# A change to a kernel

A Trainium2 kernel in raw Bass. Each change is traced through the code before it is run; then its result is given, and at the end why.

## The inputs

From the reference program:

~~~python
kernel_name = 'mk_perceiver_d1_seqx_r8_b6b185'
~~~

The reference program's inputs, by name, type and shape:

~~~text
x: float32 [16, 32, 512]
ctx_4096: float32 [16, 512, 512]
L0_xattn_W_lin1: float32 [64, 256]
L0_xattn_b_lin1: float32 [64]
L0_xattn_W_lin2: float32 [64, 256]
L0_xattn_b_lin2: float32 [64]
L0_xattn_W_conv1: float32 [32, 64]
L0_xattn_W_conv2: float32 [64, 64]
L0_xattn_W_conv3: float32 [32, 128]
L0_attn_norm_w: float32 [512]
L0_attn_in_proj_w: float32 [18560, 512]
L0_attn_conv_w: float32 [10240, 4]
L0_attn_conv_b: float32 [10240]
L0_attn_dt_bias: float32 [128]
L0_attn_A_log: float32 [128]
L0_attn_Dp: float32 [128]
L0_attn_gnorm_w: float32 [8192]
L0_attn_out_proj_w: float32 [512, 8192]
L0_ffn_w1q: float32 [1376, 128]
L0_ffn_a1: float32 [2, 512]
L0_ffn_b1: float32 [1376, 2]
L0_ffn_w3q: float32 [1376, 128]
L0_ffn_a3: float32 [2, 512]
L0_ffn_b3: float32 [1376, 2]
L0_ffn_w2q: float32 [512, 344]
L0_ffn_a2: float32 [2, 1376]
L0_ffn_b2: float32 [512, 2]
~~~

## The kernel

This version passes the check below. Parts that the changes do not touch are left out, as marked.

~~~python
from contextlib import ExitStack
import concourse.bass as bass
from concourse import mybir
F32 = mybir.dt.float32
F16 = mybir.dt.float16
I32 = mybir.dt.int32
ALU = mybir.AluOpType
ACT = mybir.ActivationFunctionType
X = mybir.AxisListType.X
B, S, D = 16, 32, 512
N = D
C = S
NT = N // 128
M = 4
K = 10
HALF = K // 2
BITS = 10
LEAD = HALF
PTS = 3
SUBS = 15
GROUPS = 12
GP = PTS * SUBS
PADN = GP * GROUPS
NSUB = (N - LEAD) // PTS + 2
GC = 32 * SUBS
RES = 3
RUNS = (0, 0, LEAD), (LEAD + 1, LEAD, N)
EXT = (LEAD + 1) * K + N + HALF - 1
EPS = 1e-5
SLOPE = 0.2
HEADS, HD, GR, NST, TAPS = 128, 64, 8, 128, 4
INNER = HEADS * HD
TOK = B * S
TT = TOK // 128
DT = D // 128
CT_ = INNER // 128
TPG = CT_ // GR
# ... lines 38 to 45 left out
        def _(sp):
            for s in semaphores:
                sp.sem_clear(s)
def chain(eng, sem):
    count = [0]
    def link(ins):
        count[0] += 1
        ins.then_inc(sem, 1)
# ... lines 54 to 60 stand in the diff
        used = []
        def sem(name):
# ... lines 63 to 69 stand in the diff
        rstd = sb("rstd", [128, 4])
        rtmp = sb("rtmp", [128, 4])
        co = sb("co", [48, N])
# ... lines 73 to 79 left out
        A = sb("A", [128, 4, 3, P64], I32)
# ... lines 81 to 93 left out
        eff = sb("eff", [128, 2, 2, C, M])
        both = sb("both", [128, 2, C])
        coarse = sb("high_w", [128, 2, C], F16)
# ... lines 97 to 101 left out
        q_out = sem("q_out")
        q_in = sem("q_in")
        q_ready = sem("q_ready")
        var_ready = sem("var_ready")
# ... lines 106 to 108 left out
        stored = sem("stored")
        keys_stored = sem("keys_stored")
        w_in = sem("w_in")
# ... lines 112 to 116 left out
        block = ctx.enter_context(nc.Block())
# ... lines 118 to 144 left out
        def _(pe):
# ... lines 146 to 154 left out
            for l, W in enumerate(weights):
                O = W["O"]
# ... lines 157 to 162 left out
        def _(act):
            for l in range(2):
                act.dma_start(lin[:, l, :], io["lin" + str(l + 1)]).then_inc(w_in, 16)
                act.dma_start(convT[:, l, :], io["convT" + str(l + 1)]).then_inc(w_in, 16)
                act.dma_start(blin[:, l:l + 1], io["blin" + str(l + 1)]).then_inc(w_in, 16)
            act.dma_start(ident[:, :], io["ident"]).then_inc(w_in, 16)
            for m in range(M):
                for tile, side, at in ((mv_key, 0, 32 * m + 2), (st_key, 1, 32 * m)):
                    act.dma_start(tile[at:at + 2, :, :, 0:N].rearrange("r h b n -> r (h b) n"), io["units"][side])\
                        .then_inc(keys_in, 16)
            act.wait_ge(var_ready, 1)
            nc.scalar.activation(sd[:, :], mv[:, :, 1], ACT.Sqrt).then_inc(sd_ready, 1)
            act.wait_ge(keys_stored, 16)
            for m in (2, 3):
                load_keys(act, m)
        @block.vector
        def _(dve):
# ... lines 180 to 183 left out
            dh, dl, sh, sl, t0, t1 = (sc[:, i:i + 1] for i in range(6, 12))
# ... lines 185 to 265 left out
            for part, row, unit in ((0, 0, 32.0), (1, 2, 1.0 / 32.0), (2, 1, 1.0)):
                v.tensor_scalar(p16[:, :, row, :], pf[:, part, :, :], unit, None, ALU.mult).then_inc(keys_ready, 1)
            link(v.memset(eff[:, :, 0, :, :].rearrange("p l c m -> p l (c m)"), 0.0))
            for l, W in enumerate(weights):
                dve.wait_ge(folded, l + 1)
                link(v.tensor_copy(W["bias"][:, :], pw[:, l, 1, 0:1]))
                link(v.tensor_reduce(W["amax"][:, :], pw[:, l, 0, 0:C + 128], X, ALU.max, apply_absolute_value=True))
                link(v.tensor_scalar(W["amax"][:, :], W["amax"][:, :], 1e-30, None, ALU.max))
# ... lines 274 to 281 stand in the diff
                O = W["O"]
                dve.wait_ge(turned, l + 1)
                link(v.tensor_copy(W["center"][:, 0:O], pw[:, l, 2, 0:O]))
                split16(v, link, W["neigh_hi"][:, 0:O], W["neigh_lo"][:, 0:O], pw[:, l, 3, 0:O])
def ranks(nc, io, scratch, rank, mv_key, st_key, keys_in):
    with ExitStack() as ctx:
        def sb(name, shape, dt=F32):
            return ctx.enter_context(nc.sbuf_tensor(name, shape, dt))
        used = []
        def sem(name):
            used.append(ctx.enter_context(nc.semaphore(name)))
            return used[-1]
# ... lines 294 to 303 left out
        block = ctx.enter_context(nc.Block())
# ... lines 305 to 323 left out
        def _(dve):
            v = nc.vector
            with dve.Fori(0, B) as b:
                for t in range(NT):
                    for m in (1, 3):
                        dve.wait_ge(compared, b * (M * NT) + (t * M + m + 1))
                        dve.wait_ge(counted, b * (2 * NT) + (2 * t + m // 2 + 1))
                        v.tensor_scalar(less[:, (2 * t + m // 2) % 4, :], diff[:, t % 2, m, :], 0.0, 0.0, ALU.is_lt,
                                        ALU.add, accum_out=rank[:, bass.ds(b + m * B, 1), t]).then_inc(counted, 1)
            dve.wait_ge(signed, B * 2 * NT + 4)
            v.tensor_scalar(rank[:, :, :].rearrange("p (a c) t -> p a c t", a=2)[:, :, 0:B, :], tally[:, :, :, :],
                            -0.5, (N - 1) / 2.0, ALU.mult, ALU.add).then_inc(scaled, 1)
        @block.scalar
        def _(act):
            with act.Fori(0, B) as b:
                for t in range(NT):
                    for m in (0, 2):
                        act.wait_ge(compared, b * (M * NT) + (t * M + m + 1))
                        act.wait_ge(signed, b * (2 * NT) + (2 * t + m // 2 + 1))
                        nc.scalar.activation(sign[:, (2 * t + m // 2) % 4, :], diff[:, t % 2, m, :], ACT.Sign,
                                             accum_out=tally[:, m // 2, bass.ds(b, 1), t]).then_inc(signed, 1)
def inverse_root(v, link, out, var, root, tmp):
    link(v.reciprocal(out, root))
    link(v.tensor_tensor(tmp, out, out, ALU.mult))
    link(v.tensor_tensor(tmp, tmp, var, ALU.mult))
    link(v.tensor_scalar(tmp, tmp, -0.5, 1.5, ALU.mult, ALU.add))
    return link(v.tensor_tensor(out, out, tmp, ALU.mult))
# ... lines 351 to 353 left out
def steps(eng, step, T, U):
    for s in list(range(U)):
        step(s % U, lambda lag, s=s: (s - lag, (s - lag) // U) if 0 <= s - lag < T else None)
    with eng.Fori(1, T // U) as i:
        for k in range(U):
# ... lines 359 to 365 stand in the diff
        used = []
        def sem(name):
            used.append(ctx.enter_context(nc.semaphore(name + "_gw" + layer)))
            return used[-1]
# ... lines 370 to 373 left out
        fb = sb("fb", [32, 2, N])
# ... lines 375 to 382 left out
        cen16 = sb("cen16", [128, 4, PADN], F16)
        QT = sb("QT", [128, 4, GROUPS, GC], F16)
# ... lines 385 to 389 left out
        f_in = [sem("f_in0"), sem("f_in1")]
# ... lines 391 to 400 left out
        q_v = sem("q_v")
        q_out = [sem(f"q_out{k}") for k in range(4)]
# ... lines 403 to 409 stand in the diff
            first = tile[:, k, at:at + 1]
            return bass.AP(first.tensor, first.offset, [first.ap[0]] + [list(d) for d in dims])
        @block.sync
        def _(sp):
            sp.dma_start(ident[:, :], io["ident"][0:32, 0:32]).then_inc(const_in, 16)
            sp.dma_start(rep[:, :], io["rep"]).then_inc(const_in, 16)
# ... lines 416 to 435 stand in the diff
        @block.gpsimd
        def _(pool):
            nc.gpsimd.memset(cen[:, :, :], 0.0).then_inc(zeroed, 1)
            nc.gpsimd.memset(cen16[:, :, :], 0.0).then_inc(zeroed, 1)
            nc.gpsimd.memset(QT[:, :, :, :].bitcast(F32), 0.0).then_inc(zeroed, 1)
            pool.wait_ge(zeroed, 3)
            for k in range(4):
                pool.sem_inc(q_out[k], QO)
        @block.vector
        def _(dve):
            v = nc.vector
            v.memset(unit[:, :], 1.0).then_inc(rank_turned, 1)
            v.tensor_scalar(minus_rank[:, :, :], rank[:, :, :], -1.0, None, ALU.mult).then_inc(rank_turned, 1)
# ... lines 449 to 514 left out
        def _(act):
# ... lines 516 to 520 left out
            def distance(b, j):
                mt = HOT + j
                nc.scalar.activation(apart[:, j % 3, :], place[:, :], ACT.Abs,
                                     bias=minus_rank[:, bass.ds(b + perm[mt // NT] * B, 1), mt % NT])\
                    .then_inc(apart_ready, 1)
            def hots(b, h, j0, j1):
                if j0 == 0:
                    distance(b, 0)
                for j in range(j0, j1):
# ... lines 530 to 533 left out
                    nc.scalar.activation(onehot[:, h, HOT + j, :], apart[:, j % 3, :], ACT.Relu, scale=-1.0,
                                         bias=unit[:, :]).then_inc(late_hot, 1)
# ... lines 536 to 559 left out
def window_attention(nc, io, scratch, layer, O, W, hmax, stat):
    T = B * GROUPS
    SL = 128 // O
    U = RV = 8
    NQ = 8
    ND = 4
# ... lines 566 to 570 left out
    with ExitStack() as ctx:
        def sb(name, shape, dt=F32):
            return ctx.enter_context(nc.sbuf_tensor(name + layer, shape, dt))
# ... lines 574 to 576 left out
        def sem(name):
            used.append(ctx.enter_context(nc.semaphore(name + "_wa" + layer)))
            return used[-1]
# ... lines 580 to 583 left out
        CT = sb("CT", [128, RV, GP], F16)
# ... lines 585 to 590 left out
        A = sb("Ap", [128, ND, GC])
# ... lines 592 to 596 left out
        pH = ps("pH", [128, 2, 512])
        const_in = sem("const_in")
# ... lines 599 to 604 stand in the diff
        scores_out = sem("scores_out")
        shifted = sem("shifted")
# ... lines 607 to 619 left out
        block = ctx.enter_context(nc.Block())
# ... lines 621 to 631 left out
        def valid(tile):
            return tile.rearrange("p (s x) -> p s x", x=32)[:, :, 0:PTS * K]
# ... lines 634 to 639 stand in the diff
                if at(0) and k % 2 == 0:
                    t, _ = at(0)
# ... lines 642 to 649 left out
                    sp.dma_start(QM[:, kq:kq + 2, 0, :], src).then_inc(q_in[kq // 2], 16)
                if at(4) and k % 2 == 0:
# ... lines 652 to 658 stand in the diff
            pe.sem_inc(projected, NQ)
            pe.sem_inc(mixed, RV // SL)
            pe.wait_ge(const_in, 32)
            def scores(k, at):
                if at(0):
                    t, r = at(0)
                    p, kq = k % 2, k % NQ
# ... lines 666 to 716 left out
        def _(dve):
# ... lines 718 to 729 left out
            def step(k, at):
# ... lines 731 to 735 left out
                if at(3):
                    (t, _), p = at(3), (k - 3) % ND
                    dve.wait_ge(exped, t + 1 + ND)
                    v.tensor_reduce(Z[:, p, :], valid(E[:, p, :]), X, ALU.add).then_inc(summed, 1)
                if at(4):
                    (t, r), k5 = at(4), (k - 4) % U
                    dve.wait_ge(probs, t + 1 + ND)
                    dve.wait_ge(mixed, pack(r, k5) + (RV - NA) // SL + 1)
                    v.transpose(AT[:, k5 % NA, :], A[:, k5 % ND, :]).then_inc(turned, 1)
# ... lines 745 to 748 left out
                if at(6) and (k - 6) % SL == SL - 1:
# ... lines 750 to 753 left out
                    v.tensor_reduce(hmax[:, bass.ds(q * GP, GP)],
                                    Hs[:, p, :].rearrange("p (n j) -> p n j", j=K), X, ALU.max).then_inc(hmax_done, 1)
# ... lines 756 to 761 stand in the diff
            pool.sem_inc(shifted, ND)
            pool.wait_ge(a_zeroed, 1)
            pool.sem_inc(probs, ND)
            def step(k, at):
                if at(1):
# ... lines 767 to 769 left out
                    nc.gpsimd.tensor_tensor(valid(Dm[:, p, :]), valid(Sc[:, p, :]),
                                            mx[:, p, :].unsqueeze(2).to_broadcast([128, SUBS, PTS * K]),
                                            ALU.subtract).then_inc(shifted, 1)
# ... lines 773 to 781 left out
        def _(act):
# ... lines 783 to 787 left out
            def step(k, at):
# ... lines 789 to 799 left out
                if at(6) and (k - 6) % SL == SL - 1:
# ... lines 801 to 803 left out
                    act.wait_ge(mixed, q + 1 + RV // SL)
                    act.wait_ge(hmax_done, q + 1)
                    nc.scalar.activation(Hs[:, p, :].rearrange("p (s x) -> p s x", x=PTS * K), rows, ACT.Copy,
                                         accum_out=stat[:, 0, bass.ds(q, 1)]).then_inc(copied, 1)
                if at(2):
# ... lines 809 to 811 left out
                    nc.scalar.activation(valid(E[:, p, :]), valid(Dm[:, p, :]), ACT.Exp, scale=32.0 ** -0.5).then_inc(exped, 1)
                if at(6) and (k - 6) % SL == SL - 1:
                    (_, r), k6 = at(6), (k - 6) % U
                    q, p = pack(r, k6), k6 // SL % 2
                    act.wait_ge(copied, q + 3)
                    act.wait_ge(squared, q + 1)
# ... lines 818 to 826 stand in the diff
        used = []
# ... lines 828 to 893 stand in the diff
        used = []
# ... lines 895 to 904 stand in the diff
        rstd = sb("rstd_j", [128, TT])
        var = sb("var_j", [128, TT])
# ... lines 907 to 955 stand in the diff
                link(v.bn_aggr(mv[:, q, :], st[:, q, :]))
            v.tensor_scalar(var[:, :], mv[:, :, 1], EPS, None, ALU.add).then_inc(var_ready, 1)
            dve.wait_ge(root_ready, 1)
# ... lines 959 to 972 stand in the diff
            W.update(amax=sb("amax" + layer, [128, 1]), bias=sb("bias" + layer, [128, 1]), O=O)
            weights.append(W)
# ... lines 975 to 996 stand in the diff
        link(v.bn_aggr(mv[:, t, :], st[:, t, :]))
    root, rstd, rtmp = (tmp[:, i, :] for i in range(3))
    act_sqrt(v.tensor_scalar(mv[:, :, 1], mv[:, :, 1], EPS, None, ALU.add))
# ... lines 1000 to 1003 left out
def mamba_prepare(nc, io, scratch, P):
    with ExitStack() as ctx:
        def sb(name, shape, dt=F32):
            return ctx.enter_context(nc.sbuf_tensor(name, shape, dt))
        used = []
        def sem(name):
            used.append(ctx.enter_context(nc.semaphore(name)))
            return used[-1]
# ... lines 1012 to 1018 stand in the diff
        mv = sb("mv_p", [128, TT, 2])
        tmp = sb("tmp_p", [128, 3, TT])
# ... lines 1021 to 1025 left out
        sp_ = sb("sp", [128, 6, TOK])
        dta = sb("dta", [128, 2, TOK])
        atok = sb("atok", [128, TT, HEADS])
        R = sb("R_p", [128, 2, HEADS, S])
# ... lines 1030 to 1036 stand in the diff
        xin_ready = sem("xin_ready")
        squares = sem("squares_p")
# ... lines 1039 to 1053 left out
        v_chain = sem("v_chain_p")
        ctx.callback(clear, nc, used)
# ... lines 1056 to 1062 stand in the diff
                sp.dma_start(dst, src).then_inc(w_in, 16)
        @block.scalar
        def _(act):
            act.wait_ge(var_ready, 1)
            nc.scalar.activation(tmp[:, 0, :], mv[:, :, 1], ACT.Sqrt).then_inc(root_ready, 1)
# ... lines 1068 to 1072 left out
            nc.scalar.activation(ms[:, 1, :], ms[:, 0, :], ACT.Sqrt).then_inc(ms_root, 1)
            act.wait_ge(w_in, 112)
            nc.scalar.activation(aneg[:, :], hp[:, 1:2], ACT.Exp)
            act.wait_ge(z_ready, 1)
            nc.scalar.activation(sp_[:, 2, :], sp_[:, 1, :], ACT.Exp, scale=-1.0).then_inc(exp_ready, 1)
            act.wait_ge(one_ready, 1)
            nc.scalar.activation(sp_[:, 4, :], sp_[:, 3, :], ACT.Ln).then_inc(ln_ready, 1)
            for n in range(TT * 8):
                q, c = n // 8, n % 8
                act.wait_ge(seg_ready, n + 1)
                nc.scalar.activation(P["decay"][:, q, 16 * c:16 * c + 16, :].rearrange("p h i -> p (h i)"),
                                     pz[:, n % 2, :], ACT.Exp).then_inc(decay_ready, 1)
        @block.vector
# ... lines 1086 to 1092 stand in the diff
            row_norm(nc, v, link, act_sqrt, x1, xin, st, mv, tmp)
            v.tensor_tensor(P["acc"][:, :, :], x1[:, :, :], xin[:, :, :], ALU.add).then_inc(xin_ready, 1)
            dve.wait_ge(squares, 1)
            v.tensor_scalar(ms[:, 0, :], ms[:, 0, :], 1.0 / D, EPS, ALU.mult, ALU.add).then_inc(ms_ready, 1)
# ... lines 1097 to 1101 left out
            dve.wait_ge(w_in, 112)
            for d in range(DT):
                dve.wait_ge(turned, d + 1)
                v.tensor_scalar(P["hT"][:, d, :], pt[:, d, :], nw[:, d:d + 1], None, ALU.mult).then_inc(hT_ready, 1)
# ... lines 1106 to 1163 left out
def mamba_states(nc, io, scratch, P):
    with ExitStack() as ctx:
        def sb(name, shape, dt=F32):
            return ctx.enter_context(nc.sbuf_tensor(name, shape, dt))
        used = []
        def sem(name):
            used.append(ctx.enter_context(nc.semaphore(name)))
            return used[-1]
        NB = 2 * GR
        W = sb("W_s", [128, 2, DT, 128])
# ... lines 1174 to 1179 left out
        c_in = sem("c_in_s")
        w_in = [sem("w_in_s0"), sem("w_in_s1")]
# ... lines 1182 to 1189 left out
        block = ctx.enter_context(nc.Block())
        @block.sync
        def _(sp):
            sp.dma_start(causal[:, :], io["causal"]).then_inc(c_in, 16)
            def step(k, at):
                if at(0):
                    t, r = at(0)
                    sp.wait_ge(projected, t + 1)
                    sp.dma_start(W[:, k, :, :], io["in_proj"][bass.ds(t + 2 * CT_, 1), :, :, :]
                                 .rearrange("a p d o -> (a p) d o")).then_inc(w_in[k], 16)
            steps(sp, step, NB, 2)
# ... lines 1201 to 1222 left out
        def _(act):
            act.wait_ge(zeroed, 1)
            act.sem_inc(padded, 2)
            act.sem_inc(silued, 2)
            def step(k, at):
                if at(0):
                    t, r = at(0)
                    act.wait_ge(projected, t + 3)
                    act.wait_ge(conved, t * TAPS + TAPS)
                    nc.scalar.activation(XP[:, k, :, TAPS - 1:], pp[:, k, :].rearrange("p (b s) -> p b s", b=B),
                                         ACT.Copy).then_inc(padded, 1)
                if at(1):
                    (t, r), k = at(1), 1 - k
                    act.wait_ge(conved, t * TAPS + 3 * TAPS)
                    nc.scalar.activation(BC[:, bass.ds(t, 1), :].rearrange("p a t -> p (a t)"),
                                         cv[:, k, :, :].rearrange("p b s -> p (b s)"), ACT.Silu).then_inc(silued, 1)
            steps(act, step, NB, 2)
# ... lines 1240 to 1258 left out
def mamba_mix(nc, io, scratch, P):
    T, U = CT_, TPG
    LATE = TAPS - 1
    with ExitStack() as ctx:
        def sb(name, shape, dt=F32):
            return ctx.enter_context(nc.sbuf_tensor(name, shape, dt))
# ... lines 1265 to 1267 left out
        def sem(name):
            used.append(ctx.enter_context(nc.semaphore(name)))
            return used[-1]
# ... lines 1271 to 1316 left out
        y_ready = sem("y_ready_m")
# ... lines 1318 to 1333 left out
        block = ctx.enter_context(nc.Block())
# ... lines 1335 to 1423 left out
        def _(act):
# ... lines 1425 to 1432 left out
            def step(k, at):
# ... lines 1434 to 1438 left out
                if at(3):
# ... lines 1440 to 1442 left out
                    nc.scalar.activation(Wo16[:, k3 % 2, 0, :], Wo[:, k3 % 2, :], ACT.Copy,
                                         scale=2.0 ** 10).then_inc(wo_high, 1)
# ... lines 1445 to 1529 left out
                        v.scalar_tensor_tensor(P["acc"][:, q, :], pO[:, q, :], rms[:, 2, q:q + 1], P["acc"][:, q, :],
                                               ALU.mult, ALU.add).then_inc(folded, 1)
# ... lines 1532 to 1594 left out
def feed_forward(nc, io, scratch, P, out):
    with ExitStack() as ctx:
        def sb(name, shape, dt=F32):
            return ctx.enter_context(nc.sbuf_tensor(name, shape, dt))
        used = []
        def sem(name):
            used.append(ctx.enter_context(nc.semaphore(name)))
            return used[-1]
# ... lines 1603 to 1621 left out
        mv = sb("mv_f", [128, TT, 2])
        tmp = sb("tmp_f", [128, 3, TT])
# ... lines 1624 to 1640 left out
        w_in = sem("w_in_f")
# ... lines 1642 to 1644 left out
        var_ready = sem("var_ready_f")
        root_ready = sem("root_ready_f")
# ... lines 1647 to 1673 left out
        stored = sem("stored_f")
        v_chain = sem("v_chain_f")
        ctx.callback(clear, nc, used)
        block = ctx.enter_context(nc.Block())
# ... lines 1678 to 1680 left out
        def _(sp):
            sp.dma_start(ident[:, :], io["ident"]).then_inc(i_in, 16)
            sp.dma_start(w13[:, 0, :], io["w1"]).then_inc(w_in, 16)
            sp.dma_start(w13[:, 1, :], io["w3"]).then_inc(w_in, 16)
            sp.dma_start(a13[:, :, :], io["a13"]).then_inc(a_in, 16)
            sp.dma_start(rows[:, :], io["rows"]).then_inc(b_in, 16)
            sp.dma_start(b13[:, :], io["b13"]).then_inc(b_in, 16)
            sp.dma_start(a2[:, :, :], io["a2"]).then_inc(w2_in, 16)
            sp.dma_start(w2[:, :, :], io["w2"]).then_inc(w2_in, 16)
            sp.dma_start(b2[:, :], io["b2"]).then_inc(w2_in, 16)
            for q in range(TT):
                sp.wait_ge(res_ready, q + 1)
                sp.dma_start(out.rearrange("b s d -> (b s) d")[q * 128:(q + 1) * 128, :], res[:, q, :])\
                    .then_inc(stored, 16)
            sp.wait_ge(stored, 16 * TT)
# ... lines 1696 to 1786 left out
        def _(pool):
            for n in range(HT):
                if n % 4:
                    pool.wait_ge(u_ready, n + 1)
                    if n % 4 == 1:
                        pool.wait_ge(u_high, n)
                        pool.wait_ge(u_split, n)
                    else:
                        pool.wait_ge(uf_ready, 3 * (n // 4) + n % 4 - 1)
                    nc.gpsimd.tensor_tensor(uf[:, n // 4, :], uf[:, n // 4, :], u[:, n % 2, :], ALU.add)\
                        .then_inc(uf_ready, 1)
        @block.tensor
        def _(pe):
# ... lines 1800 to 1843 left out
            for q in range(TT):
                po = (pg if q < 2 else pu)[:, q % 2, :]
                for r in range(FR):
                    for a, b in ((0, 0), (0, 1), (1, 0)):
                        nc.tensor.matmul(po, uf16[:, a, r, q * 128:(q + 1) * 128], W2[:, b, r, :],
# ... lines 1849 to 1859 stand in the diff
            P["hT"] = msb("hT", [128, DT, TOK])
            P["dt"] = msb("dt_tok", [128, TT, HEADS])
# ... lines 1862 to 1868 left out
def constants():
# ... lines 1870 to 1881 left out
    batch, tok = np.arange(128) // S, np.arange(128)
    same = batch[:, None] == batch[None, :]
# ... lines 1884 to 1891 stand in the diff
    c["maskL"] = np.array([[1024.0 * (i % 32 // K == n) for i in range(128)] for n in range(PTS)], np.float16)
    c["maskR"] = np.tile(np.array([-1024.0 * (x // K != n) for n in range(PTS)], np.float16), (1, SUBS))
    return c
def kernel(**inputs):
# ... lines 1896 to 1900 left out
    arrays = {
# ... lines 1902 to 1904 left out
    for n in "12":
        arrays["lin" + n] = a["L0_xattn_W_lin" + n]
# ... lines 1907 to 1913 stand in the diff
    arrays["norm_w"] = a["L0_attn_norm_w"].reshape(DT, 128).T
    arrays["head_par"] = np.stack([a["L0_attn_dt_bias"], a["L0_attn_A_log"]], 1)
# ... lines 1916 to 1934 left out
    arrays = {k: np.ascontiguousarray(v) for k, v in arrays.items()}
    io = {k: nc.dram_tensor("in_" + k, v.shape, mybir.dt.from_np(v.dtype), kind="ExternalInput").ap()
          for k, v in arrays.items()}
    out = nc.dram_tensor("out_0_dram", (B, S, D), F32, kind="ExternalOutput").ap()
    def dram(name, shape, dt=F32):
# ... lines 1940 to 1947 stand in the diff
~~~

## The check

Each version is built for the chip and then run in the instruction-level simulator with its race detector on. The run must end, and the outputs must be finite and agree with the reference within bounds. A version can fail by a data race, a semaphore race, a deadlock, NaN or inf, wrong values, a read of memory that it has not written, or a refusal by the build. The simulator fills memory that was never written with NaN and refuses most reads of bytes that still belong to an earlier tile.

## Change 1, to the kernel above

~~~diff
--- before.py
+++ after.py
@@ -54,7 +54,7 @@
         eng.wait_ge(sem, count[0])
         return ins
     return link
-def norm_and_keys(nc, io, scratch, mv_key, st_key, keys_in, weights):
+def norm_and_keys(nc, io, scratch, mv_key, st_key, keys_in, weights, latn):
     with ExitStack() as ctx:
         def sb(name, shape, dt=F32):
             return ctx.enter_context(nc.sbuf_tensor(name, shape, dt))
@@ -63,7 +63,6 @@
             used.append(ctx.enter_context(nc.semaphore(name)))
             return used[-1]
         lat = sb("lat", [128, 4, D])
-        latn = sb("latn", [128, 4, D])
         bst = sb("bst", [128, 4, 6])
         mv = sb("mv", [128, 4, 2])
         sd = sb("sd", [128, 4])
@@ -274,8 +273,9 @@
                 link(v.reciprocal(inv[:, l:l + 1], W["amax"][:, :]))
                 link(v.tensor_scalar(both[:, l, :], pw[:, l, 0, 0:C], inv[:, l:l + 1], None, ALU.mult))
                 link(v.tensor_copy(coarse[:, l, :], both[:, l, :]))
-                link(v.tensor_copy(eff[:, l, 0, :, 0], coarse[:, l, :]))
-                link(v.tensor_tensor(eff[:, l, 0, :, 1], both[:, l, :], coarse[:, l, :], ALU.subtract))
+                copies = eff[:, l, 0, :, :].rearrange("p c m -> p (c m)")
+                link(v.tensor_copy(copies[:, 0:C], coarse[:, l, :]))
+                link(v.tensor_tensor(copies[:, C:2 * C], both[:, l, :], coarse[:, l, :], ALU.subtract))
                 v.tensor_scalar(eff[:, l, 1, :, :].rearrange("p c m -> p (c m)"), pw[:, l, 0, C:C + 128],
                                 inv[:, l:l + 1], None, ALU.mult).then_inc(scaled, 1)
             for l, W in enumerate(weights):
@@ -359,7 +359,7 @@
             step(k, lambda lag, k=k: (i * U + (k - lag), i + (k - lag) // U))
     for s in range(T, T + U):
         step(s % U, lambda lag, s=s: (s - lag, (s - lag) // U) if 0 <= s - lag < T else None)
-def gather_windows(nc, io, scratch, layer, feats, runs, perm, rank):
+def gather_windows(nc, io, scratch, layer, O, feats, runs, perm, rank):
     with ExitStack() as ctx:
         def sb(name, shape, dt=F32):
             return ctx.enter_context(nc.sbuf_tensor(name + layer, shape, dt))
@@ -403,7 +403,8 @@
         QV = PTS + 1
         HOT = 10
         LATE = M * NT - HOT
-        QO = 16 * 2 * M
+        SL = 128 // O
+        QO = 16 * (M + 2)
         ctx.callback(clear, nc, used)
         block = ctx.enter_context(nc.Block())
         def rows(tile, k, at, *dims):
@@ -416,20 +417,24 @@
             sp.dma_start(place[:, :], io["place"]).then_inc(const_in, 16)
             def step(k, at):
                 if at(0):
-                    b, _ = at(0)
+                    b, i = at(0)
                     sp.wait_ge(f_used, b + 1)
                     for s0, n0, n1 in runs:
-                        sp.dma_start(fb[:, k % 2, n0:n1], feats[:, bass.ds(b, 1), s0:s0 + n1 - n0]
+                        sp.dma_start(fb[:, k % 2, n0:n1], feats[k * C:(k + 1) * C, bass.ds(i, 1), s0:s0 + n1 - n0]
                                      .rearrange("c b n -> c (b n)")).then_inc(f_in[k % 2], 16)
                 if at(3):
-                    (b, _), k = at(3), (k - 3) % 4
+                    (b, r), k = at(3), (k - 3) % 4
                     sp.wait_ge(q_v, b * QV + 5 * QV)
-                    q16, c16 = (scratch[n][:, bass.ds(b * GROUPS, GROUPS), :].rearrange("(c m) g x -> m c (g x)", m=M)
-                                for n in ("q16", "c16"))
+                    q16 = scratch["q16"].rearrange("(c m) (a g s) x -> m s c a g x", m=M, g=GROUPS, s=SL)
+                    c16 = scratch["c16"].rearrange("(m c) (a g s) x -> m s c a g x", m=2, g=GROUPS, s=SL)
+                    a = bass.ds(r * (4 // SL) + k // SL, 1)
                     for m in range(M):
-                        sp.dma_start(q16[m], QT[m * C:(m + 1) * C, k, :, :].rearrange("p g x -> p (g x)"))\
+                        sp.dma_start(q16[m, k % SL][:, a, :, :].rearrange("c a g x -> c (a g) x"),
+                                     QT[m * C:(m + 1) * C, k, :, :]).then_inc(q_out[k], 16)
+                    for m in range(2):
+                        sp.dma_start(c16[m, k % SL][:, a, :, :].rearrange("c a g x -> c (a g) x"),
+                                     cen16[m * C:(m + 1) * C, k, :].rearrange("p (g x) -> p g x", g=GROUPS))\
                             .then_inc(q_out[k], 16)
-                        sp.dma_start(c16[m], cen16[m * C:(m + 1) * C, k, :]).then_inc(q_out[k], 16)
             steps(sp, step, B, 4)
             for k in range(4):
                 sp.wait_ge(q_out[k], QO * (B // 4) + QO)
@@ -599,6 +604,7 @@
         mask_zeroed = sem("mask_zeroed")
         zeroed = [sem(f"zeroed{k}") for k in range(NQ // 2)]
         a_zeroed = sem("a_zeroed")
+        ct_zeroed = sem("ct_zeroed")
         wide_ready = sem("wide_ready")
         q_in = [sem(f"q_in{k}") for k in range(NQ // 2)]
         c_in = [sem(f"c_in{k}") for k in range(RV // 2)]
@@ -634,6 +640,7 @@
         @block.sync
         def _(sp):
             sp.wait_ge(mask_zeroed, 2)
+            sp.wait_ge(ct_zeroed, 1)
             sp.dma_start(maskL[0:PTS, :], io["maskL"]).then_inc(const_in, 16)
             sp.dma_start(maskR[0:PTS, :], io["maskR"]).then_inc(const_in, 16)
             def step(k, at):
@@ -652,7 +659,7 @@
                     (t, r), k = at(4), (k - 4) % U
                     sp.wait_ge(mixed, pack(r, k + 1) + 1)
                     k = k % RV
-                    sp.dma_start(CT[:, k:k + 2, :], scratch["c16"][:, bass.ds(t, 2), :]).then_inc(c_in[k // 2], 16)
+                    sp.dma_start(CT[0:2 * C, k:k + 2, :], scratch["c16"][:, bass.ds(t, 2), :]).then_inc(c_in[k // 2], 16)
             steps(sp, step, T, U)
         @block.tensor
         def _(pe):
@@ -756,6 +763,7 @@
             steps(dve, step, T, U)
         @block.gpsimd
         def _(pool):
+            nc.gpsimd.memset(CT[:, :, :], 0.0).then_inc(ct_zeroed, 1)
             for k in range(2, NQ, 4):
                 nc.gpsimd.memset(QX[:, k:k + 2, :, :, :].rearrange("p k w h x -> p (k w h x)").bitcast(F32), 0.0).then_inc(zeroed[k // 2], 1)
             nc.gpsimd.memset(A[:, :, :], 0.0).then_inc(a_zeroed, 1)
@@ -818,9 +826,22 @@
                     nc.scalar.activation(junk[:, p, :], Hs[:, p, :], ACT.Square,
                                          accum_out=stat[:, 1, bass.ds(q, 1)]).then_inc(squared, 1)
             steps(act, step, T, U)
-def instance_norm(nc, io, scratch, layer, O, W, hmax, stat, dst):
-    SL = 128 // O
-    PK = GROUPS // SL
+def instance_scales(v, link, dve, A, W, stat, part, mean, var, root, scale, shift, tmp, var_ready, root_ready):
+    amax, bias = W["amax"][:, :], W["bias"][:, :]
+    link(v.tensor_reduce(part[:, :, :], stat[:, :, :].rearrange("p a (b g) -> p a b g", g=GROUPS), X, ALU.add))
+    link(v.tensor_scalar(part[:, :, :], part[:, :, :], 1.0 / (N * K), None, ALU.mult))
+    link(v.tensor_tensor(tmp[:, :], part[:, 0, :], part[:, 0, :], ALU.mult))
+    link(v.tensor_tensor(var[:, :], part[:, 1, :], tmp[:, :], ALU.subtract))
+    link(v.tensor_scalar(var[:, :], var[:, :], 0.0, amax, ALU.max, ALU.mult))
+    v.tensor_scalar(var[:, :], var[:, :], amax, EPS, ALU.mult, ALU.add).then_inc(var_ready, 1)
+    link(v.tensor_scalar(mean[:, :], part[:, 0, :], amax, bias, ALU.mult, ALU.add))
+    link(v.tensor_scalar(mean[:, :], mean[:, :], -1.0, bias, ALU.mult, ALU.add))
+    dve.wait_ge(root_ready, 1)
+    inverse_root(v, link, scale[:, :], var[:, :], root[:, :], tmp[:, :])
+    link(v.tensor_tensor(shift[:, :], mean[:, :], scale[:, :], ALU.mult))
+    return link(v.tensor_scalar(scale[:, :], scale[:, :], amax, None, ALU.mult))
+def instance_norm(nc, scratch, layer, O, W, hmax, stat):
+    A = B * O // 128
     with ExitStack() as ctx:
         def sb(name, shape, dt=F32):
             return ctx.enter_context(nc.sbuf_tensor(name + layer, shape, dt))
@@ -828,66 +849,49 @@
         def sem(name):
             used.append(ctx.enter_context(nc.semaphore(name + "_in" + layer)))
             return used[-1]
-        merge = sb("merge", [128, 128])
-        part = sb("part", [128, 2, B])
-        tot = sb("tot", [128, 2, B])
-        mean = sb("mean", [128, B])
-        var = sb("var", [128, B])
-        root = sb("root", [128, B])
-        rstd = sb("rstd_i", [128, B])
-        tmp = sb("tmp_i", [128, B])
-        pm = ctx.enter_context(nc.psum_tensor("pm" + layer, [128, 512], F32))
-        merge_in = sem("merge_in")
-        part_ready = sem("part_ready")
-        merged = sem("merged")
+        part = sb("part", [128, 2, A])
+        mean = sb("mean", [128, A])
+        var = sb("var", [128, A])
+        root = sb("root", [128, A])
+        scale = sb("scale_i", [128, A])
+        shift = sb("shift_i", [128, A])
+        tmp = sb("tmp_i", [128, A])
         var_ready = sem("var_ready_i")
         root_ready = sem("root_ready_i")
+        scale_ready = sem("scale_ready")
+        y_scaled = sem("y_scaled")
         y_ready = sem("y_ready")
         stored = sem("stored_i")
         v_chain = sem("v_chain_i")
         ctx.callback(clear, nc, used)
         block = ctx.enter_context(nc.Block())
-        @block.tensor
-        def _(pe):
-            pe.wait_ge(merge_in, 16)
-            pe.wait_ge(part_ready, 1)
-            nc.tensor.matmul(pm[:, 0:2 * B], merge[:, :], part[:, :, :].rearrange("p a b -> p (a b)"),
-                             start=True, stop=True).then_inc(merged, 1)
         @block.scalar
         def _(act):
             act.wait_ge(var_ready, 1)
             nc.scalar.activation(root[:, :], var[:, :], ACT.Sqrt).then_inc(root_ready, 1)
+            act.wait_ge(scale_ready, 1)
+            for a in range(A):
+                y = hmax[:, a * PADN:(a + 1) * PADN]
+                nc.scalar.activation(y, y, ACT.Identity, scale=scale[:, a:a + 1], bias=shift[:, a:a + 1])\
+                    .then_inc(y_scaled, 1)
         @block.vector
         def _(dve):
             v = nc.vector
             link = chain(dve, v_chain)
-            amax, bias = W["amax"][:, :], W["bias"][:, :]
-            v.tensor_reduce(part[:, :, :], stat[:, :, :].rearrange("p a (b g) -> p a b g", g=PK), X, ALU.add)\
-                .then_inc(part_ready, 1)
-            link(v.tensor_scalar(hmax[:, :], hmax[:, :], amax, bias, ALU.mult, ALU.add))
-            dve.wait_ge(merged, 1)
-            link(v.tensor_scalar(tot[:, :, :], pm[:, 0:2 * B].rearrange("p (a b) -> p a b", a=2), 1.0 / (N * K), None,
-                                 ALU.mult))
-            link(v.tensor_tensor(tmp[:, :], tot[:, 0, :], tot[:, 0, :], ALU.mult))
-            link(v.tensor_tensor(var[:, :], tot[:, 1, :], tmp[:, :], ALU.subtract))
-            link(v.tensor_scalar(var[:, :], var[:, :], 0.0, amax, ALU.max, ALU.mult))
-            v.tensor_scalar(var[:, :], var[:, :], amax, EPS, ALU.mult, ALU.add).then_inc(var_ready, 1)
-            dve.wait_ge(root_ready, 1)
-            inverse_root(v, link, rstd[:, :], var[:, :], root[:, :], tmp[:, :])
-            link(v.tensor_scalar(mean[:, :], tot[:, 0, :], amax, bias, ALU.mult, ALU.add))
-            for b in range(B):
-                y = hmax[:, b * PK * GP:(b + 1) * PK * GP]
-                link(v.tensor_scalar(y, y, mean[:, b:b + 1], rstd[:, b:b + 1], ALU.subtract, ALU.mult))
-            v.scalar_tensor_tensor(hmax[:, :], hmax[:, :], SLOPE, hmax[:, :], ALU.mult, ALU.max).then_inc(y_ready, 1)
+            instance_scales(v, link, dve, A, W, stat, part, mean, var, root, scale, shift, tmp, var_ready, root_ready)
+            dve.sem_inc(scale_ready, 1)
+            for a in range(A):
+                y = hmax[:, a * PADN:(a + 1) * PADN]
+                dve.wait_ge(y_scaled, a + 1)
+                v.scalar_tensor_tensor(y, y, SLOPE, y, ALU.mult, ALU.max).then_inc(y_ready, 1)
         @block.sync
         def _(sp):
-            sp.dma_start(merge[:, :], io["merge" + layer]).then_inc(merge_in, 16)
-            sp.wait_ge(y_ready, 1)
-            for sl in range(SL):
-                sp.dma_start(dst.rearrange("c b (q l x) -> c (b q) l x", l=SL, x=GP)[:, :, sl, :],
-                             hmax[sl * O:(sl + 1) * O, :].rearrange("p (q x) -> p q x", x=GP)).then_inc(stored, 16)
-            sp.wait_ge(stored, 16 * SL)
-def join_features(nc, io, scratch):
+            for a in range(A):
+                sp.wait_ge(y_ready, a + 1)
+                sp.dma_start(scratch["f1"][:, a, :], hmax[:, a * PADN:(a + 1) * PADN]).then_inc(stored, 16)
+            sp.wait_ge(stored, 16 * A)
+def join_features(nc, io, latn, f1, f2, W, stat, x1):
+    A = B * 2 * C // 128
     with ExitStack() as ctx:
         def sb(name, shape, dt=F32):
             return ctx.enter_context(nc.sbuf_tensor(name, shape, dt))
@@ -895,10 +899,15 @@
         def sem(name):
             used.append(ctx.enter_context(nc.semaphore(name)))
             return used[-1]
-        f = sb("f_j", [4 * C, B, N])
         lat = sb("lat_j", [128, TT, D])
-        w = sb("w_j", [4 * C, C])
-        h = sb("h_j", [128, TT, N])
+        w = sb("w_j", [128, 4, 128])
+        part = sb("part_j", [128, 2, A])
+        mean = sb("mean_j", [128, A])
+        var_i = sb("var_i", [128, A])
+        root_i = sb("root_i", [128, A])
+        scale = sb("scale_j", [128, A])
+        shift = sb("shift_j", [128, A])
+        tmp_i = sb("tmp_i", [128, A])
         st = sb("st_j", [128, TT, 6])
         mv = sb("mv_j", [128, TT, 2])
         root = sb("root_j", [128, TT])
@@ -907,49 +916,60 @@
         tmp = sb("tmp_j", [128, TT])
         ph = ctx.enter_context(nc.psum_tensor("ph_j", [128, TT, 512], F32))
         w_in = sem("w_in_j")
-        f_in = [sem(f"f_in_j{q}") for q in range(TT)]
         lat_in = sem("lat_in_j")
+        var_ready_i = sem("var_ready_i")
+        root_ready_i = sem("root_ready_i")
+        scale_ready = sem("scale_ready_j")
+        y_scaled = sem("y_scaled_j")
+        y_ready = sem("y_ready_j")
         joined = sem("joined")
         var_ready = sem("var_ready_j")
         root_ready = sem("root_ready_j")
-        x_ready = sem("x_ready_j")
-        stored = sem("stored_j")
         v_chain = sem("v_chain_j")
         ctx.callback(clear, nc, used)
         block = ctx.enter_context(nc.Block())
         @block.sync
         def _(sp):
-            sp.dma_start(w[:, :], io["conv3T"]).then_inc(w_in, 16)
-            for q in range(TT):
-                bs = slice(4 * q, 4 * q + 4)
-                sp.dma_start(f[0:C, bs, :], scratch["f0"].rearrange("(b c) n -> c b n", c=C)[:, bs, :])\
-                    .then_inc(f_in[q], 16)
-                for s0, n0, n1 in RUNS:
-                    sp.dma_start(f[C:2 * C, bs, n0:n1], scratch["f1"][:, bs, s0:s0 + n1 - n0]).then_inc(f_in[q], 16)
-                    sp.dma_start(f[2 * C:4 * C, bs, n0:n1], scratch["f2"][:, bs, s0:s0 + n1 - n0])\
-                        .then_inc(f_in[q], 16)
+            sp.dma_start(w[:, :, :], io["conv3"]).then_inc(w_in, 16)
             sp.dma_start(lat[:, :, :], io["x"].rearrange("(t p) d -> p t d", p=128)).then_inc(lat_in, 16)
-            for q in range(TT):
-                sp.wait_ge(x_ready, q + 1)
-                sp.dma_start(scratch["x1"][q * 128:(q + 1) * 128, :], h[:, q, :]).then_inc(stored, 16)
-            sp.wait_ge(stored, 16 * TT)
         @block.tensor
         def _(pe):
             pe.wait_ge(w_in, 16)
             for q in range(TT):
-                pe.wait_ge(f_in[q], 16 * (1 + 2 * len(RUNS)))
-                for b in range(4):
-                    last = nc.tensor.matmul(ph[b * C:(b + 1) * C, q, :], w[:, :], f[:, 4 * q + b, :],
-                                            start=True, stop=True)
+                nc.tensor.matmul(ph[:, q, :], w[:, 0, :], latn[:, q, :], start=True, stop=False)
+                for s0, n0, n1 in RUNS:
+                    at = q * PADN + s0
+                    nc.tensor.matmul(ph[:, q, n0:n1], w[:, 1, :], f1[:, at:at + n1 - n0], start=False, stop=False)
+            for q in range(TT):
+                for e in range(2):
+                    pe.wait_ge(y_ready, 2 * q + e + 1)
+                    for s0, n0, n1 in RUNS:
+                        at = (2 * q + e) * PADN + s0
+                        last = nc.tensor.matmul(ph[:, q, n0:n1], w[:, 2 + e, :], f2[:, at:at + n1 - n0], start=False,
+                                                stop=e == 1 and n1 == N)
                 last.then_inc(joined, 1)
         @block.scalar
         def _(act):
+            act.wait_ge(var_ready_i, 1)
+            nc.scalar.activation(root_i[:, :], var_i[:, :], ACT.Sqrt).then_inc(root_ready_i, 1)
+            act.wait_ge(scale_ready, 1)
+            for a in range(A):
+                y = f2[:, a * PADN:(a + 1) * PADN]
+                nc.scalar.activation(y, y, ACT.Identity, scale=scale[:, a:a + 1], bias=shift[:, a:a + 1])\
+                    .then_inc(y_scaled, 1)
             act.wait_ge(var_ready, 1)
             nc.scalar.activation(root[:, :], var[:, :], ACT.Sqrt).then_inc(root_ready, 1)
         @block.vector
         def _(dve):
             v = nc.vector
             link = chain(dve, v_chain)
+            instance_scales(v, link, dve, A, W, stat, part, mean, var_i, root_i, scale, shift, tmp_i, var_ready_i,
+                            root_ready_i)
+            dve.sem_inc(scale_ready, 1)
+            for a in range(A):
+                y = f2[:, a * PADN:(a + 1) * PADN]
+                dve.wait_ge(y_scaled, a + 1)
+                v.scalar_tensor_tensor(y, y, SLOPE, y, ALU.mult, ALU.max).then_inc(y_ready, 1)
             for q in range(TT):
                 dve.wait_ge(joined, q + 1)
                 link(v.bn_stats(st[:, q, :], ph[:, q, :]))
@@ -959,14 +979,17 @@
             inverse_root(v, link, rstd[:, :], var[:, :], root[:, :], tmp[:, :])
             dve.wait_ge(lat_in, 16)
             for q in range(TT):
-                link(v.tensor_scalar(h[:, q, :], ph[:, q, :], mv[:, q, 0:1], rstd[:, q:q + 1], ALU.subtract, ALU.mult))
-                link(v.scalar_tensor_tensor(h[:, q, :], h[:, q, :], SLOPE, h[:, q, :], ALU.mult, ALU.max))
-                v.tensor_tensor(h[:, q, :], h[:, q, :], lat[:, q, :], ALU.add).then_inc(x_ready, 1)
-def cross_attention(nc, io, scratch):
+                link(v.tensor_scalar(x1[:, q, :], ph[:, q, :], mv[:, q, 0:1], rstd[:, q:q + 1], ALU.subtract, ALU.mult))
+                link(v.scalar_tensor_tensor(x1[:, q, :], x1[:, q, :], SLOPE, x1[:, q, :], ALU.mult, ALU.max))
+                link(v.tensor_tensor(x1[:, q, :], x1[:, q, :], lat[:, q, :], ALU.add))
+def cross_attention(nc, io, scratch, x1):
     with ExitStack() as ctx:
         def sb(name, shape, dt=F32):
             return ctx.enter_context(nc.sbuf_tensor(name, shape, dt))
         rank = sb("rank", [128, M * B, NT])
+        latn = sb("latn", [128, TT, D])
+        hmax = [sb("hmax1", [128, 4 * PADN]), sb("hmax2", [128, 8 * PADN])]
+        stat = [sb("stat1", [128, 2, 4 * GROUPS]), sb("stat2", [128, 2, 8 * GROUPS])]
         weights = []
         for layer, O in (("1", C), ("2", 2 * C)):
             W = {n: sb(n + layer, [128, O], F16) for n in ("neigh_hi", "neigh_lo", "center")}
@@ -975,22 +998,17 @@
         with ExitStack() as kctx:
             mv_key, st_key = (kctx.enter_context(nc.sbuf_tensor(n, [128, 2, B, N + 2], F16)) for n in ("mv_key", "st_key"))
             keys_in = kctx.enter_context(nc.semaphore("keys_in"))
-            norm_and_keys(nc, io, scratch, mv_key, st_key, keys_in, weights)
+            norm_and_keys(nc, io, scratch, mv_key, st_key, keys_in, weights, latn)
             ranks(nc, io, scratch, rank, mv_key, st_key, keys_in)
-        f0 = scratch["f0"].rearrange("(b c) n -> c b n", c=C)
-        for layer, O, feats, runs, perm, dst in (
-                ("1", C, f0, ((0, 0, N),), (2, 0, 3, 1), scratch["f1"]),
-                ("2", 2 * C, scratch["f1"], RUNS, (1, 3, 0, 2), scratch["f2"])):
-            with ExitStack() as lctx:
-                def lsb(name, shape, dt=F32):
-                    return lctx.enter_context(nc.sbuf_tensor(name + layer, shape, dt))
-                W = weights[int(layer) - 1]
-                hmax = lsb("hmax", [128, B * PADN * O // 128])
-                stat = lsb("stat", [128, 2, B * GROUPS * O // 128])
-                gather_windows(nc, io, scratch, layer, feats, runs, perm, rank)
-                window_attention(nc, io, scratch, layer, O, W, hmax, stat)
-                instance_norm(nc, io, scratch, layer, O, W, hmax, stat, dst)
-        join_features(nc, io, scratch)
+        f0 = scratch["f0"].rearrange("(a p) n -> p a n", p=128)
+        for l, (layer, O, feats, runs, perm) in enumerate((
+                ("1", C, f0, ((0, 0, N),), (2, 0, 3, 1)),
+                ("2", 2 * C, scratch["f1"], RUNS, (1, 3, 0, 2)))):
+            gather_windows(nc, io, scratch, layer, O, feats, runs, perm, rank)
+            window_attention(nc, io, scratch, layer, O, weights[l], hmax[l], stat[l])
+            if l == 0:
+                instance_norm(nc, scratch, layer, O, weights[l], hmax[l], stat[l])
+        join_features(nc, io, latn, hmax[0], hmax[1], weights[1], stat[1], x1)
 def row_norm(nc, v, link, act_sqrt, src, dst, st, mv, tmp):
     for t in range(TT):
         link(v.bn_stats(st[:, t, :], src[:, t, :]))
@@ -1012,7 +1030,7 @@
         ident = sb("ident_p", [128, 128])
         later = sb("later", [128, 128])
         upto = sb("upto", [128, S])
-        x1 = sb("x1_p", [128, TT, D])
+        x1 = P["acc"]
         xin = sb("xin", [128, TT, D])
         hn = sb("hn", [128, TT, D])
         st = sb("st_p", [128, TT, 6])
@@ -1030,7 +1048,6 @@
         pt = ctx.enter_context(nc.psum_tensor("pt_p", [128, 4, 512], F32))
         pd = ctx.enter_context(nc.psum_tensor("pd_p", [128, 512], F32))
         pz = ctx.enter_context(nc.psum_tensor("pz_p", [128, 2, 512], F32))
-        x_in = sem("x_in_p")
         w_in = sem("w_in_p")
         var_ready = sem("var_ready_p")
         root_ready = sem("root_ready_p")
@@ -1056,7 +1073,6 @@
         block = ctx.enter_context(nc.Block())
         @block.sync
         def _(sp):
-            sp.dma_start(x1[:, :, :], scratch["x1"].rearrange("(t p) d -> p t d", p=128)).then_inc(x_in, 16)
             for dst, src in ((P["conv"][:, :], io["conv"]), (ident[:, :], io["ident"]), (later[:, :], io["later"]), (upto[:, :], io["upto"]),
                              (nw[:, :], io["norm_w"]), (wdt[:, :, :], io["in_proj"][2 * CT_ + 2 * GR]),
                              (hp[:, :], io["head_par"])):
@@ -1086,7 +1102,6 @@
         def _(dve):
             v = nc.vector
             link = chain(dve, v_chain)
-            dve.wait_ge(x_in, 16)
             def act_sqrt(ins):
                 ins.then_inc(var_ready, 1)
                 dve.wait_ge(root_ready, 1)
@@ -1849,11 +1864,11 @@
                                          start=r + a + b == 0, stop=False)
                 nc.tensor.matmul(po, la2[:, q * 128:(q + 1) * 128], b2[:, :], start=False, stop=True).then_inc(out_mm, 1)
 def program(nc, io, scratch, out):
-    cross_attention(nc, io, scratch)
     with ExitStack() as ctx:
         def sb(name, shape):
             return ctx.enter_context(nc.sbuf_tensor(name, shape, F32))
         P = {"acc": sb("acc", [128, TT, D])}
+        cross_attention(nc, io, scratch, P["acc"])
         with ExitStack() as mctx:
             def msb(name, shape):
                 return mctx.enter_context(nc.sbuf_tensor(name, shape, F32))
@@ -1884,8 +1899,6 @@
     c["later"] = (same & (tok[:, None] > tok[None, :])).astype(np.float32)
     c["upto"] = ((tok % S)[:, None] <= np.arange(S)[None, :]).astype(np.float32)
     c["causal"] = (same & (tok[:, None] <= tok[None, :])).astype(np.float32)
-    for layer, O in (("1", C), ("2", 2 * C)):
-        c["merge" + layer] = (tok[:, None] % O == tok[None, :] % O).astype(np.float32)
     row = np.arange(38) % 32
     mid, low = row // 2 == 1, row // 2 == 2
     c["rows"] = np.stack([mid, 1 - 2.0 * mid, 1024.0 * low, 1 - 2.0 * low], 1).astype(np.float32)
@@ -1907,7 +1920,13 @@
         arrays["blin" + n] = a["L0_xattn_b_lin" + n].reshape(-1, 1)
         convT = a["L0_xattn_W_conv" + n].T
         arrays["convT" + n] = np.tile(convT, (1, 128 // convT.shape[1]))
-    arrays["conv3T"] = a["L0_xattn_W_conv3"].T
+    w = a["L0_xattn_W_conv3"].T
+    wide3 = np.zeros((128, 4, 128), np.float32)
+    for s in range(4):
+        wide3[s * C:(s + 1) * C, 0, s * C:(s + 1) * C] = w[0:C]
+        wide3[s * C:(s + 1) * C, 1, s * C:(s + 1) * C] = w[C:2 * C]
+        wide3[s % 2 * 2 * C:(s % 2 + 1) * 2 * C, 2 + s // 2, s * C:(s + 1) * C] = w[2 * C:4 * C]
+    arrays["conv3"] = wide3
     w = a["L0_attn_in_proj_w"]
     arrays["in_proj"] = w.reshape(-1, 128, DT, 128).transpose(0, 3, 2, 1)
     arrays["out_proj"] = a["L0_attn_out_proj_w"].T.reshape(CT_, 128, D)
@@ -1940,8 +1959,8 @@
         return nc.dram_tensor("scratch_" + name, shape, dt).ap()
     scratch = {"q": dram("q", (48, N), I32), "f0": dram("f0", (B * C, N)),
                "pk": dram("pk", (M, 4, B * N), F16)}
-    scratch.update({"q16": dram("q16", (128, B * GROUPS, GC), F16), "c16": dram("c16", (128, B * GROUPS, GP), F16),
-                    "f1": dram("f1", (C, B, PADN)), "f2": dram("f2", (2 * C, B, PADN)), "x1": dram("x1", (B * S, D))})
+    scratch.update({"q16": dram("q16", (128, B * GROUPS, GC), F16), "c16": dram("c16", (2 * C, B * GROUPS, GP), F16),
+                    "f1": dram("f1", (128, B // 4, PADN))})
     program(nc, io, scratch, out)
     r = run(nc, [{"in_" + k: v for k, v in arrays.items()}], core_ids=[0])
     return r.results[0]["out_0_dram"]
~~~

### Trace

1. The hunks in order.
 - `norm_and_keys`: `latn` becomes an argument. The columns of `eff[:, l, 0]` go from (c m) to (m c).
 - `gather_windows`: takes `O`. `feats` is sliced by `k*C` and `i`. The `q16` and `c16` stores are re-indexed, and `QO` = 16*(M+2).
 - `window_attention`: adds `ct_zeroed` and a memset of `CT`. The DMA fills only `CT[0:2*C]`.
 - `instance_scales` is new. `instance_norm` loses the merge matmul and stores to `f1`.
 - `join_features`: works from SBUF `latn`, `f1`, `f2`, with a [128,4,128] weight. It writes `x1`.
 - `cross_attention`: holds `hmax`, `stat` and `latn` throughout.
 - `mamba_prepare`: `x1 = P["acc"]`; `x_in` is gone.
 - `program`, constants and the DRAM list follow.

2. Centre weights. `copies[:, 0:C]` puts the coarse part in columns 0..31 and `copies[:, C:2*C]` puts the remainder in 32..63. Columns 64..127 stay at the zero of `v.memset(eff[:, :, 0, :, :]...`. After the turn, row m*32+c of `center` carries part m of channel c. The `c16` view `(m c)` with m=2 receives `cen16[m * C:(m + 1) * C, k, :]`, so row m*32+c matches. The neighbour half, `eff[:, l, 1]`, keeps (c m), and `q16` keeps `(c m)`. The products pair up as before.

3. Do rows 64..127 of `CT` hold NaN when the matmul reads them? The pool memset covers all of `CT` and increments `ct_zeroed`. The sync queue executes `sp.wait_ge(ct_zeroed, 1)` before any DMA, so the first `CT` DMA follows the memset. TensorE reaches `CT` behind `c_in`, hence behind both. The memset is the pool's first instruction and waits for nothing, so no cycle forms.

4. Gather input. `f0` is viewed `(a p) n -> p a n` with p=128. Batch b=4i+k occupies rows b*32.., that is partitions k*32.. of a=i. `at(0)` yields (4i+k, i). First trip: k=0, i=0. Middle trip: b=6 gives k=2, i=1. Last trip: b=15 gives k=3, i=3. The slice is right each time. The count on `f_in` is still one DMA per run.

5. Gather output. At lag 3, b=4r+k. For layer 1, SL=4: a=r, s=k, and the window index is (a*12+g)*4+s. For layer 2, SL=2: a=2r+k//2, s=k%2. With b=7, r=1 and k=3, so a=3, s=1 and 2a+s=7. With b=15, a=7 and s=1. The destination is [32,12,480] against `QT` [32,12,480]. For `c16` it is [32,12,45] against a `cen16` slice of 540. Merging a (size 1) with g is a plain stride SL*x.

6. Semaphore of the stores. Each trip issues 4+2 DMAs, 96 in all, and `QO` is 96. The pool's primer is `pool.sem_inc(q_out[k], QO)` and the final wait is `QO * (B // 4) + QO` = 480 = 96 + 4*96. The waits in the left-out part of this function are not visible.

7. Window packing. `hmax` is written at `q * GP` with q the pack of SL consecutive t. Consecutive t now differ in s, so partition s*O+o belongs to batch a*SL+s, and q=a*12+g. Layer 1: 48*45=2160=4*540, the width of `hmax1`. Layer 2: 96*45=4320=8*540. `stat` widths of 48 and 96 match too.

8. Is the merge matmul still needed? Slots used to split one batch; now each slot is a different batch. The sum of `stat` over g is therefore already the full sum for a channel and batch. The number of rows summed is still 540 per batch, divided by N*K as before.

9. Algebra of `instance_scales`. `mean` becomes m*amax+bias, then -1*that+bias = -m*amax. `shift` = -m*amax*rstd, and `scale` = rstd*amax after `shift` has read rstd. Then y = (h-m)*amax*rstd, equal to the old subtraction with the bias cancelled. Order: every dependent step is linked. `var` is published by `var_ready` and DVE returns through `root_ready`. The last `link` waits before `dve.sem_inc(scale_ready, 1)`, so this sequencer increment does not run ahead of the data.

10. In-place norm. ScalarE writes slab a and increments `y_scaled`; DVE waits for a+1, then writes `y_ready`; the store waits for a+1. Each semaphore has one engine incrementing it in FIFO order. The Trainium skill's ScalarE page allows scale and bias as [128,1] pointer operands. The final wait of 64 covers four stores before layer 2 reads `f1`.

11. Layer 2 reads f1. Position g*45+x of batch 4i+k lies at partition k*32+c, slab i. `RUNS` takes columns 0..4 and 6..512, within 540. This agrees with the previous per-batch order.

12. Join matmuls. `latn[:, q, :]` has partition (b%4)*32+c, the token order used for x. Slots 0 and 1 of the weight are block diagonal over four batches. For `f2`, slab 2q+e holds batches 4q+2e and 4q+2e+1 at partitions 0.. and 64..; slot 2+e maps those rows to output columns (2e+s)*32. Row blocks 0:C, C:2C and 2C:4C follow the old `f` order. No operand byte is unwritten, so zero weights meet finite data.

13. PSUM bits. Each `ph[:, q, :]` is one 2 KiB bank. The first matmul has `start=True` over all 512 columns and 128 partitions, and the later ones use `start=False`. On the PSUM page of the Trainium skill such writes add where the bit is set, so columns 0..4 and 5..511 accumulate. Columns 0..4 never see `stop=True`; does that matter? The same page says `last_mm` has no observable effect on hardware, so there the read by `bn_stats` behind `joined` gets the sums.

14. Order in join. TensorE waits for `y_ready` 2q+e+1, at most 8; DVE produces all eight before waiting for `joined`. ScalarE needs only `var_ready_i`, `scale_ready` and `var_ready`. No cycle.

15. Handover of x1. The last add per q is linked, so `P["acc"]` is complete. In `mamba_prepare` `row_norm` reads it, then `x1 + xin` overwrites it element by element in place. The tail of `row_norm` and later users of `x1` are left out. The removed `x_in` wait guarded only the removed DMA.

16. Space. `acc` (8192), both `hmax` (25920) and `stat` (1152) now live beside the key tables of 65792 bytes. `latn` only moves there; in the window phase it adds 8192 more. Join sheds `f` (32768) and `h` (8192), and the merge PSUM tile goes. The totals of the other phases cannot be formed from the printed lines.

17. Forecast. No printed line yields a fault. The riskiest new access is TensorE's full-height read of `CT`, closed by `sp.wait_ge(ct_zeroed, 1)`. What remains is SBUF space and left-out lines. A pass is expected.

Verdict before the run: it passes the check (chance of passing: 82 in 100).

### Result

The version passed the check.

## Why change 1 passed

A near version failed with a data race:

~~~text
RaceCondition: Serialization hazard (Pool instruction with Q7 core 4 writing SBUF partitions 64-79 then Pool instruction with Q7 core 0 writing SBUF partitions 64-79): the earlier instruction is Pool instruction #9 and engine Pool is only synchronized with Pool instructions through #7 when the current instruction issues; two Q7 cores both reading, or both writing, the same 16 SBUF partitions at the same time can corrupt data and hang the Pool engine (seen on trn2 hardware). Make the Pool engine wait for the earlier instruction's completion before it issues the current one.
Earlier instruction:
[cut]
~~~

From that version to this one:

~~~diff
--- before.py
+++ after.py
@@ -641,4 +641,5 @@
         def _(sp):
             sp.wait_ge(mask_zeroed, 2)
+            sp.wait_ge(ct_zeroed, 1)
             sp.dma_start(maskL[0:PTS, :], io["maskL"]).then_inc(const_in, 16)
             sp.dma_start(maskR[0:PTS, :], io["maskR"]).then_inc(const_in, 16)
@@ -666,5 +667,4 @@
             pe.sem_inc(mixed, RV // SL)
             pe.wait_ge(const_in, 32)
-            pe.wait_ge(ct_zeroed, 1)
             def scores(k, at):
                 if at(0):
@@ -764,7 +764,7 @@
         @block.gpsimd
         def _(pool):
+            nc.gpsimd.memset(CT[:, :, :], 0.0).then_inc(ct_zeroed, 1)
             for k in range(2, NQ, 4):
                 nc.gpsimd.memset(QX[:, k:k + 2, :, :, :].rearrange("p k w h x -> p (k w h x)").bitcast(F32), 0.0).then_inc(zeroed[k // 2], 1)
-            nc.gpsimd.memset(CT[2 * C:128, :, :], 0.0).then_inc(ct_zeroed, 1)
             nc.gpsimd.memset(A[:, :, :], 0.0).then_inc(a_zeroed, 1)
             pool.sem_inc(shifted, ND)
@@ -940,6 +940,5 @@
                 for s0, n0, n1 in RUNS:
                     at = q * PADN + s0
-                    nc.tensor.matmul(ph[:, q, n0:n1], w[:, 1, :], f1[:, at:at + n1 - n0], start=False, stop=False,
-                                     skip_group_check=True)
+                    nc.tensor.matmul(ph[:, q, n0:n1], w[:, 1, :], f1[:, at:at + n1 - n0], start=False, stop=False)
             for q in range(TT):
                 for e in range(2):
@@ -948,5 +947,5 @@
                         at = (2 * q + e) * PADN + s0
                         last = nc.tensor.matmul(ph[:, q, n0:n1], w[:, 2 + e, :], f2[:, at:at + n1 - n0], start=False,
-                                                stop=e == 1, skip_group_check=True)
+                                                stop=e == 1 and n1 == N)
                 last.then_inc(joined, 1)
         @block.scalar
~~~

The easiest place to break was zeroing rows 64 to 127 of `CT`, which the narrower DMA to `CT[0:2 * C, ...]` no longer fills. The near version wrote `memset(CT[2 * C:128, :, :], 0.0)` straight after the `QX` memsets, with no Pool wait between. As the message's core 0 on partitions 64-79 shows, cores are counted from the operand's start partition. In the `QX` memset (start 0) core 4 writes partitions 64-79; in the `CT` memset (start 64) core 0 writes them. The message reports that pattern, with Pool synchronized only through #7 while the earlier instruction was #9. The pair is likely the second `QX` memset, then `CT`; the message names neither.

The rule is in the message, and the GPSIMD page agrees that consecutive Pool instructions are no barrier between cores. Here `memset(CT[:, :, :], 0.0)` starts at 0, as the printed `QX` and `A` memsets do, so each core meets only its own partitions, one share after another.

Full height makes the memset overlap the DMA's rows 0 to 63. `sp.wait_ge(ct_zeroed, 1)` stands before every sync DMA of this block and orders them. The dropped TensorE wait is covered by `pe.wait_ge(const_in, 32)`: both mask DMAs are issued after the `ct_zeroed` wait. The memset is Pool's first instruction in the block and waits for nothing.

The trace in hindsight. The forecast was right. Step 3 decided it: full memset, then the sync wait, then the DMA. It closed the NaN and DMA-order risks, but never asked which Q7 cores write which partitions. Step 17 likewise took TensorE's read of `CT` as the riskiest access, so the near version's fault went untested.

The counts hold: 96 and 480 for `q_out`, 2160 and 4320 columns, 25920 and 1152 bytes.

Step 3 rested on a `c_in` wait that is left out; for rows 64 to 127 the printed `const_in` wait is enough. Step 12 took `latn` as written by left-out lines. The pass settles step 16's space doubt; the unseen waits of step 6 it settles for the simulator only. A chip run: not run.

To carry over. When a Pool memset is added or narrowed beside other Pool memsets, check each operand's start partition: where the partitions overlap, a different start gives the same 16 partitions to another core and needs a wait. If it is widened to full height instead, check that the DMA into the overlapped rows waits for it.
